# A change to a kernel

A Trainium2 kernel in Tile. Each change is traced through the code before it is run; then its result is given, and at the end why.

## The inputs

From the reference program:

~~~python
kernel_name = 'mk_gnn_resnorm_d1_gnn_r8_7450f4'
_drawn_inputs = setup_inputs
def setup_inputs(seed: int=0):
    np.random.seed(seed)
    _w = jnp.asarray
    def _rec_inputs():
        import jax
        import jax.numpy as jnp
        _gk = jax.random.key(seed)
        x = -0.0002117 + 1 * jax.random.normal(jax.random.fold_in(_gk, 1), (12500, 256), jnp.float32)
        src = jax.random.randint(jax.random.fold_in(_gk, 2), (200000,), 0, 12500, jnp.int32)
        dst = jnp.minimum((12500 * jax.random.uniform(jax.random.fold_in(_gk, 3), (200000,)) ** 2.0).astype(jnp.int32), 99999)
        _o = jnp.argsort(dst, stable=True)
        src = src[_o]
        dst = dst[_o]
        return (x, src, dst)
    x, src, dst = _rec_inputs()
    def _L0_gnn_setup():
        import jax, jax.numpy as jnp
        import numpy as np
        N_NODES = 12500
        N_EDGES = 200000
        D_FEAT = 256
        HIDDEN = 256
        OUT = 256
        def _glorot(key, shape):
            fan_in, fan_out = shape
            lim = np.sqrt(6.0 / (fan_in + fan_out))
            return jax.random.uniform(key, shape, jnp.float32, -lim, lim)
        def _sage_conv(x, src, dst, W_l, b_l, W_r):
            msgs = x[src]
            agg = jax.ops.segment_sum(msgs, dst, num_segments=N_NODES)
            deg = jax.ops.segment_sum(jnp.ones((src.shape[0],), x.dtype), dst, num_segments=N_NODES)
            mean = agg / jnp.maximum(deg, 1.0)[:, None]
            return mean @ W_l + b_l + x @ W_r
        key = jax.random.key(seed)
        ks = jax.random.split(key, 8)
        x = jax.random.normal(ks[0], (N_NODES, D_FEAT), jnp.float32)
        edge_index = jax.random.randint(ks[1], (2, N_EDGES), 0, N_NODES, jnp.int64)
        return {'x': x, 'edge_index': edge_index, 'W1_l': _glorot(ks[2], (D_FEAT, HIDDEN)), 'b1': jnp.zeros((HIDDEN,), jnp.float32), 'W1_r': _glorot(ks[3], (D_FEAT, HIDDEN)), 'W2_l': _glorot(ks[4], (HIDDEN, HIDDEN)), 'b2': jnp.zeros((HIDDEN,), jnp.float32), 'W2_r': _glorot(ks[5], (HIDDEN, HIDDEN)), 'W3': _glorot(ks[6], (HIDDEN, OUT)), 'b3': jnp.zeros((OUT,), jnp.float32)}
    _L0_gnn_all = _L0_gnn_setup()
    _L0_gnn_in = {k: v for k, v in _L0_gnn_all.items() if k in ('W1_l', 'b1', 'W1_r', 'W2_l', 'b2', 'W2_r', 'W3', 'b3')}
    del _L0_gnn_all
    return {'x': x, 'src': src, 'dst': dst, 'L0_gnn_W1_l': _L0_gnn_in['W1_l'], 'L0_gnn_b1': _L0_gnn_in['b1'], 'L0_gnn_W1_r': _L0_gnn_in['W1_r'], 'L0_gnn_W2_l': _L0_gnn_in['W2_l'], 'L0_gnn_b2': _L0_gnn_in['b2'], 'L0_gnn_W2_r': _L0_gnn_in['W2_r'], 'L0_gnn_W3': _L0_gnn_in['W3'], 'L0_gnn_b3': _L0_gnn_in['b3']}
def setup_inputs(seed=0):
    import zlib
    import numpy as np
    out = dict(_drawn_inputs(seed))
    spreads = {'L0_gnn_b1': (0.0, 0.1), 'L0_gnn_b2': (0.0, 0.1), 'L0_gnn_b3': (0.0, 0.1)}
    factors = {}
    for name, (base, spread) in spreads.items():
        noise = np.random.default_rng([zlib.crc32(name.encode()), seed]).standard_normal(out[name].shape)
        drawn = base * np.exp(spread * noise) if base else spread * noise
        out[name] = jnp.asarray(drawn.astype(out[name].dtype))
    for name, factor in factors.items():
        out[name] = (out[name] * factor).astype(out[name].dtype)
    return out
~~~

## The kernel

This version passes the check below. Parts that the changes do not touch are left out, as marked.

~~~python
from contextlib import ExitStack
from itertools import chain, islice
import concourse.bass as bass
import concourse.tile as tile
from concourse import mybir
from concourse._compat import with_exitstack
F32 = mybir.dt.float32
F32R = mybir.dt.float32r
F16 = mybir.dt.float16
BF16 = mybir.dt.bfloat16
I32 = mybir.dt.int32
U16 = mybir.dt.uint16
U8 = mybir.dt.uint8
AF = mybir.ActivationFunctionType
OP = mybir.AluOpType
PSUM = bass.MemoryType.PSUM
DRAM = bass.MemoryType.DRAM
DVE = mybir.EngineType.DVE
ACT = mybir.EngineType.Activation
PE = mybir.EngineType.PE
POOL = mybir.EngineType.Pool
IN_ORDER = mybir.DependencyInfo(mybir.DependencyClass.NoSync, mybir.DependencyReason.DATA)
LANDED = mybir.DependencyInfo(mybir.DependencyClass.Sync, mybir.DependencyReason.DATA)
P = 128
LN_EPS = 1e-5
def kernel_body(tc, x, src, dst, w1l, b1, w1r, w2l, b2, w2r, w3, b3, out):
    args = (x, src, dst, w1l, b1, w1r, w2l, b2, w2r, w3, b3, out)
    with tc.tile_pool(name="flag", bufs=1) as pool:
        flag = pool.tile([1, 1], I32, name="flag")
        by_runs(tc, *args, flag)
        unfit = tc.nc.values_load(
            flag[0:1, 0:1], min_val=0, max_val=1,
            skip_runtime_bounds_check_because="it is clamped to 0..1 where it is made")
    with tc.If(unfit > 0):
        by_sorting(tc, *args)
@with_exitstack
def by_runs(
    ctx: ExitStack,
    tc: tile.TileContext,
    x: bass.AP,
    src: bass.AP,
    dst: bass.AP,
    w1l: bass.AP,
    b1: bass.AP,
    w1r: bass.AP,
    w2l: bass.AP,
    b2: bass.AP,
    w2r: bass.AP,
    w3: bass.AP,
    b3: bass.AP,
    out: bass.AP,
    flag: bass.AP,
):
    nc = tc.nc
    N, D = x.shape
    E = src.shape[0]
    NB = -(-N // P)
    NC = D // P
    NP = NB // 2
    G, W = 4, 32
    NT = -(-E // P)
    NG = -(-NT // G)
    CH = -(-NT // P)
    FAR = 1 << 20
    SLACKS = [(0, 7), (NT - 64, 4), (NT - 16, 2), (NT - 6, 1)]
    RB = 8
    RN = RB * P
    assert D % P == 0 and E % 2 == 0 and G * W == P and NB % 2 == 0
    def slack(t):
        return [by for since, by in SLACKS if since <= t][-1]
    def at_least(t):
        return N * (max(t - slack(t), 0) / NT) ** 2 - 2
    def at_most(t):
# ... lines 74 to 80 stand in the diff
    lows = [before_node(n0, G) for n0, _ in COUNTED]
    highs = [min(t for t in range(0, NT, G) if at_least(t) >= n1) for _, n1 in COUNTED]
    FROM1, FROM2 = before_node(HOT1, 2 * G), before_node(HOT2, 2 * G)
    NONE1, NONE2 = before_node(HOT1, G), before_node(HOT2, G)
    HT = highs[-1]
    HC = -(-HT // P)
    FIRST = P
    ROOMS = [5, 5, 7, 7] + [5] * 5 + [7] * 5 + [9] * 5 + [10] * 4
    WIDEST = max(ROOMS)
    assert HT <= 32 * len(ROOMS) and lows[1] >= FIRST
    def room(t):
        return ROOMS[t // 32]
    C0 = FROM1 // P
    MIXED2 = (FROM2, FROM2 + -(-(highs[-1] - FROM2) // (2 * G)) * 2 * G)
    PAIRS = 9 * P
    groups = [(t, 2) for t in range(FROM1, PAIRS, 2 * G)] + [(t, 1) for t in range(PAIRS, NT, G)]
    n_pairs = (PAIRS - FROM1) // (2 * G)
    first2 = groups.index((FROM2, 2))
    assert MIXED2[1] <= PAIRS
    LAST, SOON = 2, 4 * G
    LATE0 = (NB - LAST) * P
    assert FROM2 + SOON <= MIXED2[1] and groups[first2 + 1] == (FROM2 + 2 * G, 2)
    last_h, missed = {}, {}
    consts = ctx.enter_context(tc.tile_pool(name="consts", bufs=1))
    dram = ctx.enter_context(tc.tile_pool(name="dram", bufs=1, space=DRAM))
    h_d = dram.tile([NB * P, D], F32, name="h_d")
    x2_d = dram.tile([P, NB, 2, D], F32, name="x2_d")
    h2_d = dram.tile([P, NB, 2, D], F32, name="h2_d")
    xw_d = dram.tile([P, NB, D], F32, name="xw_d")
    CW = DN + WIDEST
    count_d = [dram.tile([P, NP, CW], U16, name=f"count{g}_d") for g in (1, 2, 3)]
    counted_only = ExitStack()
    ctx.enter_context(counted_only)
    count_tables = counted_only.enter_context(tc.tile_pool(name="count_tables", bufs=1, side="right"))
    src_t = consts.tile([P, (CH - C0) * P], I32, name="src_t")
    lo_t = consts.tile([P, (CH - C0) * P], BF16, name="lo_t")
    lo_t2 = consts.tile([P, MIXED2[1] - MIXED2[0]], BF16, name="lo_t2")
    lo2 = consts.tile([P, len(groups)], F32, name="lo2")
    low_t = count_tables.tile([P, HT], BF16, name="low_t")
    spans = [(lows[g] // P, -(-highs[g] // P)) for g in range(NCG)]
    tiles_of = [highs[g] - lows[g] for g in range(NCG)]
    after_from = [max(t, FIRST - G) for t in lows]
    def by_group(widths, dtype, name):
        t = count_tables.tile([P, sum(widths)], dtype, name=name)
        return t, [t[:, sum(widths[:i]):sum(widths[:i + 1])] for i in range(len(widths))]
    tables, key_t = by_group(tiles_of, F32, "tables")
    unit_t = count_tables.tile([P, HT], F32, name="unit_t")
    unit_b = count_tables.tile([P, HT], BF16, name="unit_b")
    _, after_t = by_group([highs[g] - after_from[g] for g in range(NCG)], BF16, "afters")
    assert all(t % G == 0 for t in (*lows, *highs, *after_from))
    ident = consts.tile([P, P], F32, name="ident")
    LW = 130
    lanes_5 = consts.tile([P, 5, LW // 5 + 2], F16, name="lanes_5")
    lanes_4 = count_tables.tile([P, P, G], BF16, name="lanes_4")
    assert NP % 7 == 0
    lane_b = consts.tile([P, P], BF16, name="lane_b")
    SW = max(WIDEST * NP, P + WIDEST, DN)
    steps = count_tables.tile([P, SW], F16, name="steps")
    assert WIDEST * NP <= DN
    ones = consts.tile([P, 1], F32, name="ones")
    zeros_b = consts.tile([P, P], BF16, name="zeros_b")
    hist = consts.tile([P, HC, WIDEST], BF16, name="hist")
    start = consts.tile([P, HC], F32, name="start")
    TESTS = 16
    bad = consts.tile([P, TESTS], F32, name="bad")
    nc.vector.memset(bad, 0.0)
    n_tests = 0
    def test(p=P, p0=0):
        nonlocal n_tests
        n_tests += 1
        assert n_tests <= TESTS
        return bad[p0:p0 + p, n_tests - 1:n_tests]
    early = ctx.enter_context(tc.tile_pool(name="early", bufs=1))
    chosen_pool = ctx.enter_context(tc.tile_pool(name="chosen", bufs=1))
    NGOT = 4
    DW = D + 4
    got = [early.tile([P, G, DW], F32, name=f"got{i}") for i in range(NGOT)]
    X0 = DW - D
    sums = early.tile([P, NC, RN + P], F32, name="sums")
    spare = early.tile([P, RN + P], F32, name="spare")
    degs = spare[0:1]
    lists = early.tile([P, max(len(groups), sum(tiles_of[N1:]))], I32, name="lists")
    place = lists[0:1, :len(groups)]
    offs, at = [], 0
    for g, n in enumerate(tiles_of):
        if g == N1:
            at = 0
        offs.append(spare[32:33, at:at + n].bitcast(I32) if g < N1 else lists[32:33, at:at + n])
        at += n
    assert sum(tiles_of[:N1]) <= RN + P
# ... lines 171 to 208 left out
    class Gathers:
        def __init__(self, table, second):
            self.table, self.second = table, second
            self.width = D if second else D + 1
            self.hot = HOT2 if second else HOT1
# ... lines 214 to 296 left out
    HELD = [counts[1], counts[0], counts[1], counts[0], counts[0]]
    SHARE = 0.3
# ... lines 299 to 303 left out
    work = ctx.enter_context(tc.tile_pool(name="work", bufs=2))
# ... lines 305 to 318 left out
    def layer(gathers, block, n_pieces, dense, room_for, left, late=iter(())):
        queue, waiting, done = [], [], set()
# ... lines 321 to 333 left out
        def begin():
# ... lines 335 to 337 left out
            if waiting and waiting[0][0] not in AHEAD_OF:
                return
            if waiting:
                b, *of = waiting.pop(0)
# ... lines 342 to 369 left out
        def summed(before):
# ... lines 371 to 375 left out
            while begun < left_after(before[0]):
                upto[begun] = len(adds)
                if begun >= early:
                    waiting.append((begun,))
                    early = begun + 1
                begun += 1
        filler = dense(waiting)
# ... lines 383 to 399 left out
        for i in range(i0, n - left):
            before = gathers.step()
            spend(ROUND)
            for part in range(3):
                if part == 2 and before:
                    summed(before)
                if part < 2:
                    pieces(part)
                fill(room_for * (part + 1) / 3, part == 0)
# ... lines 409 to 430 left out
        while queue or waiting:
# ... lines 432 to 447 left out
    def loaded(b, back, table):
# ... lines 449 to 451 left out
        if table is h2_d:
            tc.add_manual_dep(load.ins, rows_after, LANDED, reason="the first layer's last gathers")
        return rows
    AHEAD_OF = set()
    def splitting():
        bufs = 5
        order = [*range(HOT1 // P, NB, 2), *range(0, HOT1 // P, 2)]
        assert NB % 2 == 0 and (HOT1 // P) % 2 == 0
# ... lines 460 to 473 left out
        def multiplied(i, v, x_t):
# ... lines 475 to 488 left out
            nc.sync.dma_start(x2_d[:, b:b + 2], s)
# ... lines 490 to 502 left out
    def held(i):
        def of(b):
            return each[i][:, b // 2, :DN, b % 2]
        return of
# ... lines 507 to 518 left out
    def products(n0, counts_of, table, into):
# ... lines 520 to 541 left out
        for i, t in enumerate(into):
# ... lines 543 to 546 left out
    def count(g, to):
        lo_g = lows[g]
# ... lines 549 to 577 left out
        before = None
        for t in range(lo_g, highs[g]):
# ... lines 580 to 591 left out
            nc.tensor.matmul(ps[:, :w * NP], lhsT=s, rhs=r[:, :w * NP], start=j == 0 and alone,
                             stop=j == n_in - 1, skip_group_check=not alone)
            of = ps[:, :w * NP].rearrange("p (d s) -> p s d", s=NP)
            if t < FIRST:
                if j == n_in - 1:
                    into = near[:, :, bass.ds(off_near.at(t - j), w)]
                    nc.vector.tensor_tensor(into, into, of, op=OP.add)
            else:
                copies.append(nc.scalar.copy(to[:, :, bass.ds(off_act.at(t), w)], of).ins)
                if len(copies) > 1:
                    tc.add_manual_dep(copies[-1], copies[-2].name, IN_ORDER, reason="later nodes' counts come last")
            yield count_cost(t)
            before = s, aft
            if t == FIRST - 1:
                seen = work.tile([P, NP // 7], F32, name="seen", bufs=1)
                for b in range(0, NP, 7):
                    nc.scalar.copy(to[:, b:b + 7, :NEAR], near[:, b:b + 7, :NEAR])
                    nc.vector.tensor_reduce(seen[:, b // 7:b // 7 + 1], each[1][:, b:b + 7, :NEAR],
                                            axis=mybir.AxisListType.XYZ, op=OP.add)
                    yield 0.0, 1.6, 1.4
                seen_ps = count_pool.tile([P, 512], F32, name="count_ps")
                nc.tensor.matmul(seen_ps[0:1, :NP // 7], lhsT=ones, rhs=seen, start=True, stop=True)
                n_seen = work.tile([1, 1], F32, name="n_seen", bufs=1)
                nc.vector.tensor_reduce(n_seen, seen_ps[0:1, :NP // 7], axis=mybir.AxisListType.X, op=OP.add)
                nc.vector.tensor_scalar(test(1), n_seen, float(FIRST * P), None, op0=OP.not_equal)
                yield COST_REST
    def degrees(blocks):
        ps = beside_pool.tile([P, DN], F32, name="beside_ps")
        for b in range(blocks):
            n0 = b * P
            chunks = [c for c in range(HC) if at_most((c + 1) * P) + WIDEST > n0 and at_least(c * P) <= n0 + P]
            for c in chunks:
                begins = work.tile([P, P + WIDEST], BF16, name="begins")
                nc.vector.tensor_scalar(begins, steps[:, :P + WIDEST], start[:, c:c + 1], float(WIDEST - n0),
                                        op0=OP.subtract, op1=OP.is_equal)
                for k in range(WIDEST):
                    nc.tensor.matmul(ps[:, b:b + 1], lhsT=begins[:, WIDEST - k:WIDEST - k + P],
                                     rhs=hist[:, c, k:k + 1], start=c == chunks[0] and k == 0,
                                     stop=c == chunks[-1] and k == WIDEST - 1)
                yield COST_DEGREES
        deg = work.tile([P, blocks], F32, name="d_deg", bufs=1)
        nc.vector.tensor_scalar(deg, ps[:, :blocks], 1.0, None, op0=OP.max)
        nc.vector.reciprocal(rdeg[:, :blocks], deg)
    COST_DEGREES, COST_REST, COST_SPLIT = (0.5, 0.25, 0.0), (0.0, 0.0, 0.3), (0.95, 1.25, 0.7)
    COST_TURN, COST_AHEAD = (0.5, 0.0, 0.37), (0.95, 0.0, 0.0)
    COST_PRODUCT = (1.0, 0.0, 0.62)
    def count_cost(t):
        n = room(t) * NP
        on_dve = 0.40 + 0.00026 * n
        if t < FIRST:
            return n / 2350, on_dve + (0.5 if t % G == G - 1 else 0.0), 0.0
        return n / 2350 + 0.06, on_dve + 0.1, 0.24 + 0.00094 * n
    def mixed(*parts):
        left = [[what, whole, 0.0] for what, whole in parts]
        while left:
            p = min(left, key=lambda p: p[2] / p[1])
            cost = next(p[0], None)
            if cost is None:
                left.remove(p)
            else:
                p[2] += max(cost)
                yield cost
    def moved(out, in_):
        for b0 in range(0, NP, 7):
            nc.sync.dma_start(out[:, b0:b0 + 7], in_[:, b0:b0 + 7])
            yield COST_REST
    def dense(waiting, made):
        ready = []
        for p in made:
            if isinstance(p[0], float):
                yield p
            else:
                ready.append(p)
        waiting.extend(ready)
    def counting(*gs):
        def one_by_one():
            for g in gs:
                yield from count(g, HELD[g])
        return one_by_one(), sum(max(count_cost(t)) for g in gs for t in range(lows[g], highs[g]))
    def moving(out, in_):
# ... lines 672 to 678 stand in the diff
        soon_src = work.tile([P, SOON], I32, name="soon_src", tag="d_deg", bufs=1)
        soon_key = work.tile([P, SOON], F32, name="soon_key", tag="begins")
        soon_far = work.tile([P, SOON], F32, name="soon_far", tag="begins")
        e = FROM2 - C0 * P
        nc.vector.tensor_copy(soon_key, src_t[:, e:e + SOON])
        nc.vector.tensor_scalar(soon_src, soon_key, float(LATE0 - 1), None, op0=OP.min)
        nc.vector.tensor_scalar(soon_key, soon_key, -float(LATE0), None, op0=OP.add)
        nc.vector.tensor_scalar(soon_far, soon_key, 0.0, 1000.0, op0=OP.is_ge, op1=OP.mult)
        nc.vector.tensor_tensor(soon_lo, soon_far, lo_t2[:, :SOON], op=OP.add)
        yield COST_REST
        ps = [count_pool.tile([P, 512], F32, name="count_ps") for _ in range(LAST)]
        live = range(NONE2, FROM2 + SOON)
        for t in live[::2]:
            c = t - FROM2
            from_last = work.tile([P, 2, LAST * P], BF16, name="from_last", tag="low")
            for k in range(2):
                nc.vector.tensor_scalar(from_last[:, k], steps[:, :LAST * P], soon_key[:, c + k:c + k + 1], None,
                                        op0=OP.is_equal)
            to = work.tile([P, 2, W], BF16, name="to", tag="aft")
            nc.vector.tensor_tensor(to, lo_t2[:, c:c + 2].unsqueeze(2).to_broadcast([P, 2, W]),
                                    lane_b[:, :W].unsqueeze(1).to_broadcast([P, 2, W]), op=OP.is_equal)
            for k in range(2):
                for i in range(LAST):
                    at = (t + k - live.start) * W
                    nc.tensor.matmul(ps[i][:, at:at + W], lhsT=from_last[:, k, i * P:(i + 1) * P], rhs=to[:, k],
                                     start=True, stop=True)
            yield 0.3, 0.9, 0.0
        for i in range(LAST):
            part = work.tile([P, len(live), W], BF16, name="missed", tag="x_sb")
            nc.scalar.copy(part, ps[i][:, :len(live) * W].rearrange("p (t w) -> p t w", w=W))
            missed[i] = part
        yield 0.0, 0.0, 0.9
    def stages_1(waiting):
        nonlocal rows_pool, wide_pool
        nc.vector.memset(counts[0][:, :, DN:], 0.0)
        pair_cost = max(COST_SPLIT) + max(COST_AHEAD) + 2 * max(COST_TURN)
        yield [counting(3), (chain(testing(), degrees(HOT1 // P)), 42.0 + 12.0),
               (splitter, (NB // 2 - n_split / 4) * pair_cost)]
        split_only.close()
        rows_pool = layer_1.enter_context(tc.tile_pool(name="rows_1", bufs=1))
        wide_pool = rows_pool
        into = [rows_pool.tile([P, NC, 256], F32, name=f"sums_{i}", bufs=1) for i in range(2)]
        nc.vector.memset(counts[1][:, :, DN:], 0.0)
        counted_2, cost_2 = counting(2)
        yield [passed(waiting, 1536, held(0), x2_d, into), (chain(late_rows(), counted_2), cost_2 + 7.0),
# ... lines 724 to 732 stand in the diff
        yield [passed(waiting, 2048, held(0), h2_d, into)]
        for g in range(1, 4):
            yield [passed(waiting, COUNTED[g][0], streamed(count_d[g - 1]), h2_d, into)]
    def staged(stages):
        def run(waiting):
            for parts in stages(waiting):
                yield from mixed(*parts)
        return run
    def load_rows(table, n_rows, b, name, tag=None, pool=None):
        t = (pool or work).tile([P, D], F32, name=name, tag=tag or name)
        n = min(P, n_rows - b * P)
        if n < P:
            nc.vector.memset(t, 0.0)
        nc.sync.dma_start(t[:n], table[b * P:b * P + n, :])
        return t
    def transposed(t, ps, name, tag=None, relu=False):
        for c in range(NC):
            nc.tensor.transpose(ps[:, c], t[:, c * P:(c + 1) * P], ident)
        s = work.tile([P, NC, P], F32, name=name, tag=tag or name)
        nc.scalar.activation(s, ps[:, :NC], AF.Relu if relu else AF.Copy)
        return s
    def ring(b):
        r = (b % RB) * P
        return sums[:, :, r:r + P], degs[:, r:r + P]
    def overlap(b, with_deg):
        if b % RB == 0:
            s, d = ring(b)
            nc.vector.tensor_add(s, s, sums[:, :, RN:])
            nc.scalar.copy(sums[:, :, RN:], zeros)
            if with_deg:
                nc.vector.tensor_add(d, d, degs[:, RN:])
                nc.scalar.copy(degs[:, RN:], zeros[0:1, 0])
    def settled(op, since):
        for add in adds[since:]:
            tc.declare_no_dep(op.ins, add, reason="these sums are of later blocks")
        tc.add_manual_dep(op.ins, adds[since - 1].name, LANDED, reason="the block's sums")
    def sage(b, agg, since, wl, own):
        ps = block_bank()
        for c in range(NC):
            product = nc.tensor.matmul(ps[:, 0], lhsT=agg[:, c], rhs=wl[:, c], start=c == 0,
                                       stop=c == NC - 1)
            if since:
                settled(product, since)
        if since:
            settled(nc.scalar.copy(agg, zeros), since)
        given.add(b)
        nc.vector.scalar_tensor_tensor(own, ps[:, 0], rdeg[:, b:b + 1], own, op0=OP.mult, op1=OP.add)
        return own
    def block_bank():
        if block_pool is None:
            t = mixed_pool.tile([P, 4, P], F32, name="block_ps", tag="mixed")
        else:
            t = block_pool.tile([P, 4, P], F32, name="block_ps")
        return t.rearrange("p (two a) l -> p two (a l)", two=2)
    def turned():
        t = block_bank()
        return t.rearrange("p two (a l) -> p (two a) l", l=P)
    def first_block(b, agg=None):
        assert b in AHEAD_OF
        own = work.tile([P, D], F32, name="own", bufs=3)
        nc.sync.dma_start(own, xw_d[:, b])
        of_ring = agg is None
        deg_row, since = None, None
        yield 0.0, 0.0, 0.0
        def summed(ps):
            nonlocal agg, deg_row, since
            overlap(b, True)
            agg, deg_row = ring(b)
            since = upto[b]
            r = (b % RB) * P
            settled(nc.tensor.transpose(ps[:, NC], spare[:, r:r + P], ident), since)
        def degree(ps):
            deg = work.tile([P, 1], F32, name="deg")
            nc.vector.tensor_scalar(deg, ps[:, NC, 0:1], 1.0, None, op0=OP.max)
            nc.vector.reciprocal(rdeg[:, b:b + 1], deg)
        known = of_ring and b in upto
        if known:
            ps = turned()
            summed(ps)
        nc.vector.tensor_add(own, own, biases[:, 0])
# ... lines 813 to 950 left out
    part = soon_done.tile([P, 1], I32, name="part")
    nc.gpsimd.iota(part, pattern=[[1, 1]], base=0, channel_multiplier=1)
# ... lines 953 to 962 left out
    def columns(t, cs, to, name, t0=0, a=None, b=None, bank=None, narrow=True):
# ... lines 964 to 998 left out
    def others(cs, hot, to, name, a=None, b=None, bank=None):
# ... lines 1000 to 1004 left out
    others(cold, HOT1, lo_t, "lo")
# ... lines 1006 to 1021 left out
    after = mixed_pool.tile([P, 4, P], F32, name="after", tag="mixed").rearrange("p a l -> p (a l)")[:, :len(groups)]
    nc.tensor.matmul(after, lhsT=sel, rhs=firsts, start=True, stop=False)
    nc.tensor.matmul(after, lhsT=sel0, rhs=firsts[0:1], start=False, stop=True)
    within = soon_done.tile([P, 1], I32, name="within")
    nc.vector.tensor_scalar(within, part, W - 1, None, op0=OP.bitwise_and)
    within_f = soon_done.tile([P, 1], F32, name="within_f")
    nc.vector.tensor_copy(within_f, within)
    first_tables = nc.vector.tensor_scalar(lo2, after, within_f, None, op0=OP.add)
    nc.vector.memset(ones, 1.0)
    nc.scalar.copy(sums.rearrange("p c n -> p (c n)"), zero.to_broadcast([P, NC * (RN + P)]))
    nc.scalar.copy(spare, zero.to_broadcast([P, RN + P]))
    in_order.close()
    def later(op):
        tc.add_manual_dep(op.ins, first_tables.ins.name, LANDED, reason="the first gathers' tables")
    ctx.enter_context(tc.manual_schedule(engines={PE, POOL}))
    gathers_1 = Gathers(x, False)
    splitter = splitting()
    n_split = 0
    def some_split(n):
        nonlocal n_split
        for _ in range(n):
            n_split += next(splitter, None) is not None
    def early_round():
        before = gathers_1.step()
        if before:
            gathers_1.summed(*before, set())
    early_round()
    some_split(EARLY_SPLITS[0])
    later(nc.vector.tensor_copy(steps, steps_f))
    later(nc.vector.tensor_copy(lanes_4, lane.unsqueeze(2).to_broadcast([P, P, G])))
    bits = soon_done.tile([P, HC, P], I32, name="bits")
    low = soon_done.tile([P, HC, P], F32, name="low")
    later(nc.vector.tensor_scalar(bits, src_i[:, :HC], P - 1, None, op0=OP.bitwise_and))
    nc.vector.tensor_copy(low, bits)
    columns(low, (0, HC), low_t, "low", 0, 0, HT, narrow=False)
    early_round()
    some_split(EARLY_SPLITS[1])
    high = soon_done.tile([P, HC, P], F32, name="high")
    bits = soon_done.tile([P, HC, P], I32, name="bits2")
    nc.vector.tensor_scalar(bits, src_i[:, :HC], 7, 1, op0=OP.arith_shift_right, op1=OP.bitwise_and)
    nc.vector.tensor_scalar(low, bits, 255.0, 1.0, op0=OP.mult, op1=OP.add)
    columns(low, (0, HC), unit_t, "unit", 0, 0, HT, narrow=False)
    nc.vector.tensor_copy(unit_b, unit_t)
    early_round()
    some_split(EARLY_SPLITS[2])
    nc.vector.tensor_scalar(bits, src_i[:, :HC], 8, None, op0=OP.arith_shift_right)
    nc.vector.tensor_copy(high, bits)
    later(nc.vector.tensor_copy(start[:, 0:1], fours_i))
    nc.vector.tensor_copy(start[:, 1:], first[:, 1:HC])
    f1 = later_on.tile([1, HC * P], F32, name="f1")
    later(nc.vector.tensor_copy(f1, f1_i))
    off_f = later_on.tile([1, HC * P], F32, name="off_f")
    ends_of = later_on.tile([P, 2, HC], F32, name="ends_of")
    nc.vector.tensor_copy(ends_of[:, 0], start)
    later(nc.vector.tensor_copy(ends_of[:, 1], nxt_i[:, :HC, P - 1]))
    all_keys = later_on.tile([P, HC, P], F32, name="all_keys")
    nc.vector.scalar_tensor_tensor(all_keys, dst_f[:, :HC], float(NP), high, op0=OP.mult, op1=OP.add)
    most_c = max(b - a for a, b in spans)
    ats = [later_on.tile([P, 2, HC], F32, name=f"at{i}") for i in range(2)]
    keys = [later_on.tile([P, most_c, P], F32, name=f"key{i}") for i in range(2)]
    def tables_of(g, bank=None):
        c0, c1 = spans[g]
        n = c1 - c0
        ats.reverse()
        at = ats[0]
        nc.vector.tensor_scalar(at[:, :, :n], ends_of[:, :, c0:c1], float(COUNTED[g][0]),
                                float(COUNTED[g][1]), op0=OP.max, op1=OP.min)
        nc.vector.tensor_scalar(at[:, :, :n], at[:, :, :n], float(NP), None, op0=OP.mult)
        for i, (to, name, since) in enumerate(((key_t[g], "key", lows[g]), (after_t[g], "aft", after_from[g]))):
            key = keys[i]
            nc.vector.tensor_tensor(key[:, :n], all_keys[:, c0:c1],
                                    at[:, i, :n].unsqueeze(2).to_broadcast([P, n, P]), op=OP.subtract)
            columns(key, (c0, c1), to, name, c0, since, highs[g], bank=bank, narrow=False)
        of = off_f[:, lows[g]:highs[g]]
        nc.vector.tensor_scalar(of, f1[:, lows[g]:highs[g]], float(COUNTED[g][0]), float(COUNTED[g][1]),
                                op0=OP.max, op1=OP.min)
        nc.vector.tensor_scalar(offs[g], of, -float(COUNTED[g][0]), None, op0=OP.add)
        if lows[g] < FIRST:
            nc.vector.tensor_scalar(offs[g][:, :FIRST - lows[g]], of[:, :FIRST - lows[g]],
                                    float(int(at_most(FIRST))), None, op0=OP.min)
    tables_of(3)
    early_round()
    some_split(EARLY_SPLITS[3])
    setup_ps.close()
# ... lines 1106 to 1112 stand in the diff
        nc.vector.memset(zeros_b, 0.0)
        yield 0.5, 1.5, 0.0
        nxt_f = nxt_i.bitcast(F32)
        later(nc.vector.tensor_copy(nxt_f, nxt_i))
        nc.vector.scalar_tensor_tensor(scr, dst_f, 0.0, nxt_f, op0=OP.add, op1=OP.is_gt,
                                       accum_out=test())
        yield 0.0, 2.9, 0.0
        nc.vector.tensor_scalar(nxt_f, dst_f, float(N), None, op0=OP.is_lt)
        nc.vector.scalar_tensor_tensor(scr[:, C0:], rel[:, C0:], float(W), nxt_f[:, C0:], op0=OP.is_ge,
                                       op1=OP.mult, accum_out=test())
        yield 0.0, 2.4, 0.0
        scr2 = later_on.tile([P, len(groups)], F32, name="scr2")
        nc.vector.tensor_scalar(scr2, lo2, float(P), 0.0, op0=OP.is_ge, op1=OP.add,
                                accum_out=test())
        law, scr4 = (later_on.tile([1, NG], F32, name=name) for name in ("law", "scr4"))
        for sign in (-1, 1):
            for since, by in SLACKS:
                c = -(-since // G)
                later(nc.vector.tensor_scalar(law[:, c:], fours[:, c:], float(G) / NT,
                                              float(sign * by) / NT, op0=OP.mult, op1=OP.add))
            nc.vector.tensor_scalar(law, law, 0.0, None, op0=OP.max)
            nc.vector.tensor_tensor(law, law, law, op=OP.mult)
            nc.vector.tensor_scalar(scr4, f4[0:1], -float(sign), None, op0=OP.add)
            nc.vector.scalar_tensor_tensor(scr4, law, float(N), scr4, op0=OP.mult,
                                           op1=OP.is_gt if sign < 0 else OP.is_lt,
                                           accum_out=test(1))
            yield 0.0, 2.5, 0.0
        roomy = later_on.tile([P, HC], F32, name="roomy")
        nc.vector.memset(roomy, float(FAR))
        for t in range(0, HT, 32):
            n = min(32, HT - t)
            nc.vector.memset(roomy[t % P:t % P + n, t // P:t // P + 1], float(room(t)))
        yield 0.0, 2.2, 0.0
        nc.vector.tensor_tensor(rel[:, :HC], dst_f[:, :HC],
                                start.unsqueeze(2).to_broadcast([P, HC, P]), op=OP.subtract)
        nc.vector.scalar_tensor_tensor(scr[:, :HC], rel[:, :HC], 0.0,
                                       roomy.unsqueeze(2).to_broadcast([P, HC, P]),
                                       op0=OP.add, op1=OP.is_ge, accum_out=test())
        yield 0.0, 1.8, 0.0
        hist_f = later_on.tile([P, HC, WIDEST], F32, name="hist_f")
        for k in range(WIDEST):
            nc.vector.tensor_scalar(scr[:, :HC], rel[:, :HC], float(k), None, op0=OP.is_equal)
            nc.vector.tensor_reduce(hist_f[:, :, k], scr[:, :HC], axis=mybir.AxisListType.X, op=OP.add)
            yield 0.0, 1.4, 0.0
        nc.vector.tensor_copy(hist, hist_f)
        nc.vector.tensor_tensor(off_f[:, 1:], f1[:, 1:], f1[:, :-1], op=OP.subtract)
        nc.vector.tensor_tensor(off_f[:, FIRST - 1:FIRST], f1[:, FIRST:FIRST + 1],
                                f1[:, FIRST - G:FIRST - G + 1], op=OP.subtract)
        yield 0.0, 1.2, 0.0
        scr5, most = (t.rearrange("p c l -> p (c l)")[0:1, :HC * P] for t in (scr, nxt_f))
        nc.vector.tensor_scalar(scr5[:, FIRST:HT], off_f[:, FIRST:HT], 1.0, 0.0, op0=OP.is_lt, op1=OP.add,
                                accum_out=test(1))
        nc.vector.memset(most[:, FIRST - 1:FIRST + 1], float(room(FIRST - 1)))
        ends = [t for t in range(FIRST, HT) if t + 1 == HT or room(t + 1) != room(t)]
        for a, b in zip([FIRST - 1] + ends, ends):
            nc.vector.memset(most[:, a + 2:b + 2], float(room(b)))
        nc.vector.scalar_tensor_tensor(scr5[:, FIRST - 1:HT], off_f[:, FIRST - 1:HT], 0.0,
                                       most[:, FIRST - 1:HT], op0=OP.add, op1=OP.is_gt,
                                       accum_out=test(1))
        yield 0.0, 2.2, 0.0
    beside_pool = ctx.enter_context(tc.tile_pool(name="beside_ps", bufs=1, space=PSUM))
# ... lines 1174 to 1180 stand in the diff
    x_pool = ctx.enter_context(tc.tile_pool(name="x_in", bufs=3))
    h_pool = ctx.enter_context(tc.tile_pool(name="h_in", bufs=2))
    rows_pool = ctx.enter_context(tc.tile_pool(name="rows_2", bufs=1))
    wide_pool = ctx.enter_context(tc.tile_pool(name="wide_2", bufs=1, side="right"))
    PAIRS_IN, WIDE = 4, 6
    sums_a, sums_b = rows_pool.tile([P, NC, 256], F32, name="sums_a"), split[:, 0]
    w3_sb = split[:, 1]
    with tc.tile_pool(name="result", bufs=1) as su:
        bad_ps = block_bank()
        nc.tensor.matmul(bad_ps[0:1, 0, :TESTS], lhsT=ones, rhs=bad, start=True, stop=True)
        n_bad = su.tile([1, 1], F32, name="n_bad")
        nc.vector.tensor_reduce(n_bad, bad_ps[0:1, 0, :TESTS], axis=mybir.AxisListType.X, op=OP.add)
        nc.vector.tensor_scalar(flag, n_bad, 1.0, None, op0=OP.min)
    for t0 in range(NONE2, FROM2 + SOON, G):
        four = x_pool.tile([P, LAST, G, W], F32, name="missed_f", tag="x_in")
        for i in range(LAST):
            nc.scalar.copy(four[:, i], missed[i][:, t0 - NONE2:t0 - NONE2 + G])
        for k in range(G):
            missed[t0 + k] = four[:, :, k]
    gathers_2 = Gathers(h_d, True)
    gathers_2.step()
    loads.clear()
    w2l_sb, w2r_sb = weight(w2l, "w2l_sb", "wl", nc.sync), weight(w2r, "w2r_sb", "wr", nc.sync)
    loads.append(nc.sync.dma_start(biases[:, 0], b2[None, :].to_broadcast([P, D])))
    loads.append(nc.sync.dma_start(w3_sb, w3.rearrange("(c p) f -> p c f", p=P)))
    for late in loads:
        tc.add_manual_dep(late.ins, gathers_2.landing[0], LANDED, reason="the first gathers")
    layer(gathers_2, last_block, 6, staged(stages_2), 5.07, 14)
@with_exitstack
def by_sorting(
    ctx: ExitStack,
    tc: tile.TileContext,
    x: bass.AP,
    src: bass.AP,
    dst: bass.AP,
    w1l: bass.AP,
    b1: bass.AP,
    w1r: bass.AP,
    w2l: bass.AP,
    b2: bass.AP,
    w2r: bass.AP,
    w3: bass.AP,
    b3: bass.AP,
    out: bass.AP,
):
    nc = tc.nc
    N, D = x.shape
    E = src.shape[0]
    NB = -(-N // P)
    NC = D // P
    EP = max(p for p in range(1, P + 1) if E % p == 0)
    EC = E // EP
    NT = (E + NB * (P - 1)) // P
    NCHUNK = next(c for c in (4, 2, 1) if EC % c == 0)
    CW = EC // NCHUNK
    NONE = 128
    FAR = float((1 << 23) + P - 1)
    assert D % P == 0 and D + 1 <= 512 and NB <= P and P * NT < (1 << 23)
    consts = ctx.enter_context(tc.tile_pool(name="consts", bufs=1))
    dram = ctx.enter_context(tc.tile_pool(name="dram", bufs=1, space=DRAM))
    edges_d = dram.tile([P * NT, 1], I32, name="edges_d")
    h_d = dram.tile([NB * P, D], F32, name="h_d")
    edges_sb = consts.tile([P, NT], I32, name="edges_sb")
    rows = consts.tile([P, NT], I32, name="rows")
    lo_f = consts.tile([P, NT], F32, name="lo_f")
    block = consts.tile([1, NT], I32, name="block")
    diff = consts.tile([P, P], I32, name="diff")
    nc.gpsimd.iota(diff, pattern=[[1, P]], base=0, channel_multiplier=-1)
    lane = consts.tile([P, P], F32, name="lane")
    nc.gpsimd.iota(lane, pattern=[[1, P]], base=0, channel_multiplier=0,
                   allow_small_or_imprecise_dtypes=True)
    ident = consts.tile([P, P], F32, name="ident")
    nc.vector.tensor_scalar(ident, diff, 0.0, None, op0=OP.is_equal)
    ones = consts.tile([P, P], F32, name="ones")
    nc.vector.memset(ones, 1.0)
    def weight(w, name):
        t = consts.tile([P, NC, w.shape[1]], F32, name=name)
        nc.scalar.dma_start(t, w.rearrange("(c p) f -> p c f", p=P))
        return t
    w1l_sb, w1r_sb = weight(w1l, "w1l_sb"), weight(w1r, "w1r_sb")
# ... lines 1261 to 1295 left out
        before = sort.tile([P, P], F32, name="before")
        nc.vector.tensor_scalar(before, diff, 0.0, None, op0=OP.is_gt)
# ... lines 1298 to 1393 left out
    work = ctx.enter_context(tc.tile_pool(name="work", bufs=2))
# ... lines 1395 to 1524 left out
~~~

## The check

Each version is built for the chip and then run in the instruction-level simulator with its race detector on. The run must end, and the outputs must be finite and agree with the reference within bounds. A version can fail by a data race, a semaphore race, a deadlock, NaN or inf, wrong values, a read of memory that it has not written, or a refusal by the build. The simulator fills memory that was never written with NaN and refuses most reads of bytes that still belong to an earlier tile. Tile gives a tile its slot at its first write; tiles of one tag take their slots in the order in which the code first writes them, while other ready work may be reordered; a deadlock over slots is found when the kernel is built. The race detector takes semaphore waits and drains, with what follows from them, as order. Queue order serves between TensorE's matmuls and transposes, except in the row-tile case below; on another engine it does not order a compute instruction's write after an earlier compute instruction's read, whatever the distance. It also counts as data races, when nothing orders them, two engines on one PSUM bank and 32-partition quadrant, reads included; two matmuls from different row tiles of one tiling mode into one bank and quadrant; and two Pool instructions in which different Q7 cores both read or both write the same 16 partitions, the cores being counted from each operand's start partition. A wait on an engine's compute instruction covers its earlier compute instructions. Most reads of SBUF or PSUM bytes last written under another tensor's name are refused, padding included.

## Change 1, to the kernel above

~~~diff
--- before.py
+++ after.py
@@ -74,7 +74,7 @@
         return N * ((t + slack(t)) / NT) ** 2 + 2
     DN = 512
     COUNTED = [(0, 512), (512, 1024), (1024, 1536), (1536, 2048), (2048, 2560)]
-    HOT1, HOT2, N1 = 2048, 2560, 4
+    HOT1, HOT2, N1 = 2560, 2560, 5
     NCG = len(COUNTED)
     def before_node(n, step):
         return max(t for t in range(0, NT, step) if t == 0 or at_most(t) < n)
@@ -672,7 +672,6 @@
         return moved(out, in_), NP // 7 * max(COST_REST)
     def passed(waiting, n0, counts_of, table, into):
         return dense(waiting, products(n0, counts_of, table, into)), NB * max(COST_PRODUCT)
-    last_count = count(4, HELD[4])
     def late_rows():
         nonlocal soon_src
         assert SOON <= HOT1 // P
@@ -724,9 +723,8 @@
                moving(count_d[2], counts[0])]
         yield [passed(waiting, 1024, held(1), x2_d, into), counting(1), moving(count_d[1], counts[1])]
         yield [passed(waiting, 512, held(0), x2_d, into), counting(0), moving(count_d[0], counts[0])]
-        part = int(SHARE * tiles_of[4])
-        yield [passed(waiting, 0, held(1), x2_d, into),
-               (islice(last_count, part), part * max(count_cost(lows[4])))]
+        yield [passed(waiting, 0, held(1), x2_d, into), counting(4)]
+        yield [passed(waiting, 2048, held(0), x2_d, into)]
     def stages_2(waiting):
         into = sums_a, sums_b
         yield [passed(waiting, 0, held(1), h2_d, into)]
@@ -1106,7 +1104,7 @@
     def count_bank():
         return count_pool.tile([P, 512], F32, name="count_ps").rearrange("p (a l) -> p a l", l=P)
     def testing():
-        for g in (2, 1, 0, *range(N1, NCG)):
+        for g in (2, 1, 0, *range(4, NCG)):
             tables_of(g, count_bank)
             yield 0.7, 3.0, 1.2
         others((MIXED2[0] // P, -(-MIXED2[1] // P)), HOT2, lo_t2, "lo2", *MIXED2, bank=count_bank)
@@ -1174,7 +1172,7 @@
     rows_pool, wide_pool = None, None
     with ExitStack() as layer_1:
         count_pool = layer_1.enter_context(tc.tile_pool(name="count_ps", bufs=3, space=PSUM))
-        layer(gathers_1, first_block, 3, staged(stages_1), 5.05, 8, last_count)
+        layer(gathers_1, first_block, 3, staged(stages_1), 5.6, 8)
     rows_after = strips[-1]
     counted_only.close()
     block_pool = ctx.enter_context(tc.tile_pool(name="block_ps", bufs=3, space=PSUM))
~~~

### Trace

1. The diff, hunk by hunk.
- Constants: `HOT1` 2048 to 2560, `N1` 4 to 5; `HOT2` stays 2560. This moves `FROM1`, `NONE1`, `C0`, `groups`, `n_pairs`, `first2`, `offs`, and the widths of `spare` and `lists` uses.
- `last_count = count(4, HELD[4])` is removed.
- `stages_1` end: the part-count of group 4 is replaced by `counting(4)`, then a new stage `passed(waiting, 2048, held(0), x2_d, into)`.
- `testing`: `range(N1, NCG)` becomes `range(4, NCG)`.
- `layer(...)`: 5.05 becomes 5.6, and the `late` argument is dropped.

2. Numbers. N=12500, E=200000, NT=ceil(1562.5)=1563, NB=98, NP=49. `at_most(t)` = 12500((t+slack)/1563)^2+2. For n=2560: sqrt(2558/12500)=0.45237, times 1563 gives 707.06; slack 7 gives t<700.06. `before_node(2560,8)`: 696 (87*8). Step 4: 700, at_most(700)=12500*(707/1563)^2+2=2557.6+2=2559.6, below 2560, so NONE=700. For 2048: sqrt(2046/12500)=0.40457, 632.35, t<625.35: FROM1 was 624.

3. `C0 = FROM1 // P`: formerly 624//128=4, now 696//128=5. FROM2=696 as before. highs[4]: at_least>=2560: sqrt(2562/12500)=0.45273*1563=707.6, +7=714.6, so 716. MIXED2=(696, 696+ceil(20/16)... G=4, 2G=8: ceil(20/8)=3, 24) = (696,720). SOON=16: 712<=720 holds. PAIRS=1152; `groups` starts at 696: (696,2) is index 0, so first2=0. `groups[first2 + 1]` is (704,2), assertion holds. The pair range is (1152-696)/8=57 exactly; was 66.

4. Does `src_t` still hold tile 696? `e = FROM2 - C0 * P` = 696-640=56; SOON 16 ends at 72. Width (CH-C0)*P = (13-5)*128=1024. Closed. `lo_t` starts at column 640 and `others(cold, HOT1, ...)` uses the same C0 as far as printed.

5. Space of `offs`. highs: 512: sqrt(514/12500)=0.20278*1563=316.9+7=323.9, 324. 1024: sqrt(1026/12500)=0.28649, 447.8+7, 456. 1536: sqrt(1538/12500)=0.35077, 548.3+7=555.3, 556. 2048: sqrt(2050/12500)=0.40497, 632.97+7=639.97, 640. lows: 0; 512: sqrt(510/12500)=0.20199,315.7-7=308.7, 308; 1024: sqrt(1022/12500)=0.28593,446.9-7=439.9, 436; 1536: sqrt(1534/12500)=.35031,547.5-7=540.5, 540; 2048: 624 (step 4; 625.35). Widths 324,148,120,100,92: sum 784. `RN+P`=1152, so `assert sum(tiles_of[:N1]) <= RN + P` holds.

6. Does placing group 4's `offs` in `spare[32:33]` collide? `spare` is cleared over all partitions by `nc.scalar.copy(spare, zero...)`, before `tables_of`. Row 32 columns up to 784 hold offsets during layer 1. `settled(nc.tensor.transpose(ps[:, NC], spare[:, r:r + P], ident), since)` reads all 128 partitions of `spare`; the offsets there are int32 bits of small integers, that is denormals as FP32, and group 3 already stands in that row. Only column 0 is taken, from partition 0. The denormal bits are finite. Closed. Previously group 4 lived in `lists[32:33]`, likely because its count ran late; now it is counted in stages, but `lists` max() for `sum(tiles_of[5:])`=0 is fine.

7. `tables_of(4)` is called in `testing` for 4 and its order 2,1,0,4 is unchanged; group 3 precedes. `range(4, 5)` includes 4 as `range(N1, NCG)` did. Closed.

8. `HELD[4]`=counts[0]. Stages: held(1) at n0=0 is group 1?? `HELD[0]`=counts[1]: group 0 counted at stage n0=512 into counts[1], used next by `held(1)`. `counting(4)` writes counts[0] while `passed(0, held(1))` reads counts[1]. Then `passed(2048, held(0))` reads counts[0]. Before that, `moving(count_d[0], counts[0])` stores group 1 one stage earlier; Tile orders the overwrite. In layer 2, first `passed(0, held(1))` and `passed(2048, held(0))` still match.

9. Do the blocks wait for the added product? `while queue or waiting` drains what is left, `late=iter(())` is a printed default, and the second layer passes none. For HOT1//P=20: `(HOT1 // P) % 2 == 0` holds, the order list is 39 plus 10 = 49 pairs, covering all of 98 blocks. The body of `layer` between is left out.

10. Degrees of blocks 16 to 19: `degrees(HOT1 // P)` runs 20 blocks. For block 19, n0=2432: HC=ceil(716/128)=6, so chunks reach tile 767, and `at_least(716)>=2560` shows no tile past HT contributes. Block 0 begins at chunk 0. `deg` is [P,20], tag `d_deg` shared with `soon_src` [P,16]: 80 bytes, max taken. PSUM columns 20 of 512. `assert SOON <= HOT1 // P` is 16<=20. Closed.

11. Does the ring tolerate starting at block 20, where 20%8=4, rather than 16%8=0? The ring address for block 20 is 512; blocks 20 to 23 fill 512..1023, spill goes to RN.., and `overlap(24)` folds the spill into slot 0 with its degrees. The second layer already starts at 2560 in the same `sums`. `sums` and `spare` are zeroed from start. Closed for printed lines; the Gathers body is left out.

12. Do layer-2 waits lose anything with `last_count` gone? `count_pool` closes after `layer`; all of count 4 is now inside the staged filler, ahead of `counted_only.close()`, so its tables are read before release. `rows_after = strips[-1]` is unaffected in form. `live` is range(700,712), 12*32=384 columns.

13. Space: `src_t` loses 512 bytes and `lo_t` 256 per partition; nothing grows but 16 bytes of `d_deg`. No pool is added.

14. Forecast: the riskiest new access is the read of counts[0] by `passed(..., 2048, held(0), x2_d, into)`, closed by `counting(4)` finishing in the stage before it, since `staged` runs `mixed` to exhaustion stage by stage. The offsets' new home in `spare` row 32 is closed by the 784 of 1152 columns and by degrees using row 0 only. No printed line yields a fault; the remaining doubt is in left-out bodies of `Gathers` and `layer`. A pass is expected.

Verdict before the run: it passes the check (chance of passing: 77 in 100).

### Result

The version passed the check. It also gave the right result on a Trainium2 chip.

## Why change 1 passed

A near version read memory that it had not written, or went out of bounds:

~~~text
RuntimeError: Attempt to read data for sbuf tensor tables_79 (id: 12) accessed memory that's uninitialized
~~~

From that version to this one:

~~~diff
--- before.py
+++ after.py
@@ -1105,5 +1105,5 @@
         return count_pool.tile([P, 512], F32, name="count_ps").rearrange("p (a l) -> p a l", l=P)
     def testing():
-        for g in (2, 1, 0, *range(N1, NCG)):
+        for g in (2, 1, 0, *range(4, NCG)):
             tables_of(g, count_bank)
             yield 0.7, 3.0, 1.2
~~~

The weakest place is group 4's tables. `key_t` slices one tile, `tables`, and `tables_of(g)` is the printed writer of `key_t[g]`, `after_t[g]` and `offs[g]`. In the passing kernel `range(N1, NCG)` with `N1` 4 and `NCG` 5 yielded group 4. The change sets `N1` to 5, so that same range would be empty. The near version kept it, so its `testing` built only groups 2, 1 and 0, beside the earlier `tables_of(3)`. Nothing printed then wrote group 4's part of `tables`, and the run stopped with `sbuf tensor tables_79 ... uninitialized`. The reader is likely `count(4, ...)`, whose table-reading lines are left out.

`range(4, NCG)` puts the call back, in the first stage; `counting(4)` comes in a later one. `staged` exhausts each stage before the next, so the slice is written first. `offs[4]` now falls in `spare[32:33]`, columns 692 to 784 of 1152, after `spare` is cleared. The deciding rule, that most reads of unwritten bytes are refused, comes from the message and the check.

The trace in hindsight. Step 7 decided it, but closed in two lines: it found group 4 still built, without saying that the old `range(N1, NCG)` would now be empty. Step 14 named the read of `counts[0]` as riskiest; the near run shows the unwritten part of `tables` was what the edit had to prevent. The recounts hold: widths 324, 148, 120, 100 and 92 sum to 784, `FROM1` is 696, `C0` is 5. Step 6's reason for the old home in `lists` is a guess. Steps 9 and 11 lean on left-out bodies of `layer` and `Gathers`; the pass settles those doubts for these inputs.

To carry over. When a constant such as `N1` both places buffers and bounds a loop that fills them, re-evaluate each range that uses it and check that every group still read has a writer.
